# A change to a kernel

A Trainium2 kernel in raw Bass. Each change is traced through the code before it is run; then its result is given, and at the end why.

## The inputs

From the reference program:

~~~python
kernel_name = 'mk_vit_tower_cls_d1_tok_img256_r4_ca5121'
~~~

The reference program's inputs, by name, type and shape:

~~~text
x: float32 [128, 64, 64, 3]
cls_tok: float32 [1, 1, 64]
L0_tok_fc0_w: float32 [3, 32]
L0_tok_fc0_b: float32 [32]
L0_tok_sw0: float32 [32, 32, 20, 20]
L0_tok_cw0: float32 [32, 32]
L0_tok_cb0: float32 [32]
L0_tok_sw1: float32 [32, 32, 20, 20]
L0_tok_cw1: float32 [32, 32]
L0_tok_cb1: float32 [32]
L0_tok_sw2: float32 [32, 32, 20, 20]
L0_tok_cw2: float32 [32, 32]
L0_tok_cb2: float32 [32]
L0_tok_sw3: float32 [32, 32, 20, 20]
L0_tok_cw3: float32 [32, 32]
L0_tok_cb3: float32 [32]
L0_tok_fc1_w: float32 [32, 64]
L0_tok_fc1_b: float32 [64]
L0_tok_fc2_w: float32 [64, 1]
L0_tok_fc2_b: float32 [1]
L0_attn_in_w: float32 [64, 64]
L0_attn_in_b: float32 [64]
L0_attn_ln_g: float32 [64]
L0_attn_ln_b: float32 [64]
L0_attn_inproj_w: float32 [256, 64]
L0_attn_conv_w: float32 [128, 4]
L0_attn_conv_b: float32 [128]
L0_attn_xproj_w: float32 [48, 128]
L0_attn_dtproj_w: float32 [128, 16]
L0_attn_dtproj_b: float32 [128]
L0_attn_A_log: float32 [128, 16]
L0_attn_Dp: float32 [128]
L0_attn_outproj_w: float32 [64, 128]
L0_attn_out_w: float32 [64, 64]
L0_attn_out_b: float32 [64]
L0_attn_oln_g: float32 [64]
L0_attn_oln_b: float32 [64]
L0_ffn_gate_w: float32 [64, 16]
L0_ffn_gate_b: float32 [16]
L0_ffn_w1: float32 [16, 64, 128]
L0_ffn_b1: float32 [16, 128]
L0_ffn_w2: float32 [16, 128, 64]
L0_ffn_b2: float32 [16, 64]
L0_ffn_gamma: float32 [64]
L0_ffn_beta: float32 [64]
~~~

## The kernel

This version passes the check below. Parts that the changes do not touch are left out, as marked.

~~~python
import numpy as np
from contextlib import ExitStack
import concourse.bass as bass
from concourse import mybir
F32 = mybir.dt.float32
ACT = mybir.ActivationFunctionType
ALU = mybir.AluOpType
P = 128
B, H, W, CH, CIN = 128, 64, 64, 32, 3
M = 20
KR = 2 * M
CHUNK = 16
GI = 4
NG = CHUNK // GI
NCHUNK = B // CHUNK
LAYERS = 4
NB = 8
BC = 512
J = 4
KG = M // J
GX = NB * BC
DFT_N = 96
MIX_N = 96
MIX_K = 5
SK = M * 2 * CHUNK
FC1 = 64
def dft_constants():
    k, n = np.arange(M), np.arange(H)
    ang = 2 * np.pi * np.outer(n, k) / H
    cos, sin = np.cos(ang), np.sin(ang)
    fwd_w = np.zeros((P, DFT_N))
    fwd_re, fwd_im = np.zeros((P, DFT_N)), np.zeros((P, DFT_N))
    inv_h = np.zeros((P, P))
    inv_w = np.zeros((P, P))
    a = np.where(k == 0, 1.0, 2.0)
    for b in range(2):
        n0, k0 = 64 * b, KR * b
        fwd_w[n0:n0 + 64, k0:k0 + M] = cos / 8
        fwd_w[n0:n0 + 64, k0 + M:k0 + KR] = -sin / 8
        fwd_re[n0:n0 + 64, k0:k0 + KR:2] = cos / 8
        fwd_re[n0:n0 + 64, k0 + 1:k0 + KR:2] = -sin / 8
        fwd_im[n0:n0 + 64, k0:k0 + KR:2] = sin / 8
        fwd_im[n0:n0 + 64, k0 + 1:k0 + KR:2] = cos / 8
        inv_h[k0:k0 + KR:2, n0:n0 + 64] = cos.T / 8
        inv_h[k0 + 1:k0 + KR:2, n0:n0 + 64] = -sin.T / 8
        inv_w[k0:k0 + M, n0:n0 + 64] = (a * cos / 8).T
        inv_w[k0 + M:k0 + KR, n0:n0 + 64] = (-a * sin / 8).T
    return np.concatenate([fwd_w, fwd_re, fwd_im, inv_h, inv_w, np.eye(P)], 1).astype(np.float32)
def fno_program(nc, t, nchunk=NCHUNK):
    ctx = ExitStack()
    with ctx:
        def sb(name, shape):
            return ctx.enter_context(nc.sbuf_tensor(name, shape, F32))
        def sem(name):
            return ctx.enter_context(nc.semaphore(name))
        consts = sb("dft_consts", [P, 3 * DFT_N + 3 * P])
        fwd_w = consts[:, 0:DFT_N]
        fwd_h = [consts[:, DFT_N:2 * DFT_N], consts[:, 2 * DFT_N:3 * DFT_N]]
        inv_h = consts[:, 3 * DFT_N:3 * DFT_N + P]
        inv_w = consts[:, 3 * DFT_N + P:3 * DFT_N + 2 * P]
        ident = consts[:, 3 * DFT_N + 2 * P:3 * DFT_N + 3 * P]
        fc0_rhs = sb("fc0_rhs", [P, CH * 16])
        pw_rhs = sb("pw_rhs", [P, LAYERS, CH * J])
        dc_bias = sb("dc_bias", [CH, LAYERS, 2 * CHUNK])
# ... lines 65 to 68 left out
        fc2_bias = sb("fc2_bias", [P, 1])
        coords = sb("coords", [P, 2, NB * P])
        mix_w = sb("mix_w", [P, KG * M, P])
        S = sb("S", [P, 2, KG, CHUNK, M, 2])
        D = sb("D", [P, CH, 2 * KR])
        V = sb("V", [P, P, CH])
        x_T = sb("x_T", [P, CH, P])
        x_X = sb("x_X", [P, NG, GX])
        Y = sb("Y", [P, 2 * KR, CH])
        y_flat = Y[:, :, :].rearrange("p k c -> p (k c)")
        rows_out = y_flat[:, 0:NG * BC].rearrange("p (g n) -> p g n", g=NG)
        N_G1 = 8
        g1 = x_T[:, :, :].rearrange("p c n -> p (c n)").rearrange("p (a n) -> p a n", a=N_G1)
        ev = [ctx.enter_context(nc.psum_tensor(f"ev{i}", [P, BC], F32)) for i in range(4)]
        ga = [ctx.enter_context(nc.psum_tensor(f"ga{i}", [P, BC], F32)) for i in range(3)]
        fc2_ps = ctx.enter_context(nc.psum_tensor("fc2_ps", [P, BC], F32))
        N_EV, N_GA = len(ev), len(ga)
        cleared = sem("cleared")
        const_in = sem("const_in")
        bias_ready = sem("bias_ready")
        coords_in = [sem(f"coords_in{i}") for i in range(2)]
        mixw_in = sem("mixw_in")
        ev_ready = sem("ev_ready")
        ev_taken = sem("ev_taken")
        ga_ready = sem("ga_ready")
        ga_taken = sem("ga_taken")
        g1_used = sem("g1_used")
        rows_ready = sem("rows_ready")
        stored = sem("stored")
        TURN_D, INV_T, TURN_X, FWD_W, FWD_H, MIX_T = 5, 8, 8, 8, 2, KG * M // MIX_K
        TURN_V = TURN_S = TURN_X // 2
        EV_FIRST = NG * (TURN_V + FWD_W + FWD_H)
        EV_MID = MIX_T + NG * (TURN_D + INV_T + TURN_V + FWD_W + FWD_H)
        EV_LAST = MIX_T + NG * (TURN_D + INV_T + TURN_V)
        EV_CHUNK = EV_FIRST + (LAYERS - 1) * EV_MID + EV_LAST
        GA_MID = NG * (NB + TURN_S)
        G1_T = 16
        GA_LAST = NG * (NB + TURN_S + G1_T)
        GA_CHUNK = LAYERS * GA_MID + GA_LAST
        def phases(eng, run):
            def chunk_phases(chunk):
                ev_c, ga_c = chunk * EV_CHUNK, chunk * GA_CHUNK
                run("first", chunk, ev_c, ga_c, None)
                with eng.Fori(0, LAYERS - 1) as layer:
                    run("mid", chunk, ev_c + layer * EV_MID + EV_FIRST, ga_c + layer * GA_MID + GA_MID, layer)
                run("last", chunk, ev_c + (EV_FIRST + (LAYERS - 1) * EV_MID), ga_c + LAYERS * GA_MID, LAYERS - 1)
            with eng.Fori(0, nchunk) as chunk:
                chunk_phases(chunk)
        zeroed = [fc0_rhs[:, :], pw_rhs[:, :, :].rearrange("p a b -> p (a b)"),
                  fc2_lhs[:, :, :].rearrange("p a b -> p (a b)"),
                  mix_w[:, :, :].rearrange("p a b -> p (a b)"), D[:, :, :].rearrange("p a b -> p (a b)"),
                  V[:, :, :].rearrange("p a b -> p (a b)"),
# ... lines 121 to 123 left out
        def _(pool):
            for tile in zeroed:
                pool.memset(tile, 0.0).then_inc(cleared, 1)
            pool.memset(coords[:, :, :].rearrange("p a b -> p (a b)"), 1.0).then_inc(cleared, 1)
        once = [(consts[:, :], t["dft"])]
        for h in range(16):
# ... lines 130 to 132 left out
        for l in range(LAYERS):
            for q in range(J):
                once.append((pw_rhs[CH * q:CH * q + CH, l, CH * q:CH * q + CH], t["cw"][l]))
# ... lines 136 to 144 left out
        def _(sp):
            sp.wait_ge(cleared, len(zeroed) + 1)
            sp.nop().then_inc(stored, 16)
            def load_coords(chunk, g):
                sp.dma_start(coords[0:48, g % 2, :], t["coords"][bass.ds(chunk * NG + g, 1), :, :]
                             .rearrange("a p n -> (a p) n")).then_inc(coords_in[g % 2], 16)
            def load_mix(l):
                for j in range(J):
                    sp.dma_start(mix_w[CH * j:CH * j + CH, :, CH * j:CH * j + CH], t["sw"][l * J + j])\
                        .then_inc(mixw_in, 16)
            for g in range(2):
                load_coords(0, g)
            with nc.allow_non_contiguous_dma(reason="small weights, once"):
                for dst, src in once:
                    sp.dma_start(dst, src).then_inc(const_in, 16)
            load_mix(0)
            def chunk_loads(chunk, more):
                for g in range(2, NG):
                    sp.wait_ge(ga_taken, chunk * GA_CHUNK + (g - 2) * (NB + TURN_S) + NB + 1)
                    load_coords(chunk, g)
                if more:
                    for g in range(2):
                        sp.wait_ge(ga_taken, chunk * GA_CHUNK + (g + 2) * (NB + TURN_S) + NB + 1)
                        load_coords(chunk + 1, g)
                for l in range(1, LAYERS):
                    sp.wait_ge(ev_taken, chunk * EV_CHUNK + EV_FIRST + (l - 1) * EV_MID + MIX_T + 1)
                    load_mix(l)
                if more:
                    sp.wait_ge(ev_taken, chunk * EV_CHUNK + EV_FIRST + (LAYERS - 1) * EV_MID + MIX_T + 1)
                    load_mix(0)
                for g in range(NG):
                    sp.wait_ge(rows_ready, chunk * NG + g + 2)
                    rows = t["maps"][bass.ds(chunk * NG + g, 1), :, :].rearrange("a p n -> (a p n)")
                    rows = rows.rearrange("(b i q j w) -> j i q b w", b=2, i=NB, q=4, j=J)
                    for q in range(J):
                        sp.dma_start(rows[q], rows_out[CH * q:CH * q + NB, g, :]
                                     .rearrange("i (q b w) -> i q b w", q=4, b=2)).then_inc(stored, 16)
            if nchunk > 1:
                with sp.Fori(0, nchunk - 1) as chunk:
                    chunk_loads(chunk, True)
            chunk_loads(nchunk - 1, False)
            sp.wait_ge(stored, 16 * J * nchunk * NG + 16)
        @block.tensor
        def _(pe):
            pe.nop().then_inc(g1_used, 1)
            pe.nop().then_inc(g1_used, 1)
            pe.wait_ge(const_in, 16 * len(once))
            pe.wait_ge(bias_ready, 1)
            def run(kind, chunk, ev0, ga0, layer):
                n = {"ev": 0, "ga": 0}
                def ev_tile():
                    i = n["ev"]
                    pe.wait_ge(ev_taken, ev0 + max(i - N_EV + 1, 0) + 1)
                    n["ev"] += 1
                    return ev[i % N_EV]
                def ga_tile():
                    i = n["ga"]
                    pe.wait_ge(ga_taken, ga0 + max(i - N_GA + 1, 0) + 1)
                    n["ga"] += 1
                    return ga[i % N_GA]
                def mix():
                    if kind == "last":
                        pe.wait_ge(mixw_in, (chunk * LAYERS + LAYERS) * (16 * J))
                    else:
                        pe.wait_ge(mixw_in, (chunk * LAYERS + layer + 1) * (16 * J))
                    for i in range(MIX_T):
                        ps = ev_tile()
                        kg, k0 = i // (M // MIX_K), i % (M // MIX_K) * MIX_K
                        for k in range(MIX_K):
                            k1 = min(k0 + k, M - MIX_N // (2 * CHUNK))
                            out = ps[:, MIX_N * k:MIX_N * k + MIX_N]
                            dc = i == 0 and k == 0
                            last = pe.matmul(out, mix_w[:, kg * M + k0 + k, :],
                                             S[:, 0, kg, :, k1:k1 + MIX_N // (2 * CHUNK), :]
                                             .rearrange("p b k r -> p k b r"),
                                             start=True, stop=not dc)
                            if dc:
                                last = pe.matmul(out[:, 0:2 * CHUNK], ident[0:CH, :], dc_bias[:, bass.ds(layer, 1), :]
                                                 .rearrange("p a b -> p (a b)"), start=False, stop=True)
                        last.then_inc(ev_ready, 1)
                def turn_d(g):
                    for i in range(TURN_D):
                        ps = ev_tile()
                        for s in range(4):
                            u = 4 * i + s
                            b_hi, r, kg = u // (2 * KG), (u // KG) % 2, u % KG
                            b0 = g * GI + 2 * b_hi
                            rows = S[:, r, kg, b0:b0 + 2, :, :].rearrange("p b k r -> p (b k r)")
                            last = pe.transpose(ps[0:2 * KR, P * s:P * s + P], rows, ident)
                        last.then_inc(ev_ready, 1)
                def inverse_h(d_at):
                    pe.wait_ge(ev_taken, ev0 + d_at + 1)
                    for i in range(INV_T):
                        ps = ev_tile()
                        for s in range(4):
                            last = pe.matmul(ps[0:2 * KR, P * s:P * s + P], D[:, 4 * i + s, :], inv_h,
                                             start=True, stop=True)
                        last.then_inc(ev_ready, 1)
                    return n["ev"]
                def project_coords(g):
                    pe.wait_ge(coords_in[g % 2], (chunk * (NG // 2) + g // 2 + 1) * 16)
                    for i in range(NB):
                        ps = ga_tile()
                        pe.matmul(ps[:, :], coords[:, g % 2, P * i:P * i + P], fc0_rhs[:, :],
                                  start=True, stop=True).then_inc(ga_ready, 1)
                def inverse_w_and_pointwise(g, v_at):
                    pe.wait_ge(ev_taken, ev0 + v_at + 1)
                    for i in range(NB):
                        ps = ga_tile()
                        v = V[:, 16 * i:16 * i + 16, :].rearrange("p n c -> p (n c)")
                        pe.matmul(ps[:, :], inv_w, v, start=True, stop=False)
                        for q in range(4):
                            col = (4 * i + q) * P
                            last = pe.matmul(ps[:, P * q:P * q + P], x_X[:, g, col:col + P],
                                             pw_rhs[:, bass.ds(layer, 1), :].rearrange("p a n -> p (a n)"),
                                             start=False, stop=q == 3)
                        last.then_inc(ga_ready, 1)
                def turn_x(g):
                    written = n["ga"] - NB
                    for i in range(TURN_X):
                        pe.wait_ge(ga_taken, ga0 + written + i + 2)
                        ps = ga_tile() if i % 2 else ev_tile()
                        for q in range(4):
                            col = (4 * i + q) * P
                            last = pe.transpose(ps[:, P * q:P * q + P], x_X[:, g, col:col + P], ident)
                        last.then_inc(ga_ready if i % 2 else ev_ready, 1)
                    return n["ev"]
                def forward_w():
                    for i in range(FWD_W):
                        ps = ev_tile()
                        for s in range(4):
                            c = 4 * i + s
                            last = pe.matmul(ps[:, DFT_N * s:DFT_N * s + DFT_N],
                                             x_T[:, c, :], fwd_w, start=True, stop=True)
                        last.then_inc(ev_ready, 1)
                    return n["ev"]
                def forward_h(y_at):
                    pe.wait_ge(ev_taken, ev0 + y_at + 1)
                    for b_hi in range(FWD_H):
                        ps = ev_tile()
                        for kg in range(KG):
                            for r in range(2):
                                k0 = KR * b_hi + M * r + J * kg
                                last = pe.matmul(ps[:, DFT_N * kg:DFT_N * kg + DFT_N],
                                                 Y[:, k0:k0 + J, :].rearrange("p j c -> p (j c)"), fwd_h[r],
                                                 start=r == 0, stop=r == 1)
                        last.then_inc(ev_ready, 1)
                def head(g, x_at):
                    ga_base = n["ga"]
                    def fc2(i):
                        pe.wait_ge(ga_taken, ga0 + ga_base + J * i + J + 1)
                        if i == 0:
                            pe.wait_ge(rows_ready, chunk * NG + g + 1)
                        for q in range(J):
                            last = pe.matmul(fc2_ps[CH * q:CH * q + CH, :], fc2_lhs[:, i, :],
                                             g1[:, (J * i + q) % N_G1, :], start=i == 0, stop=i == NB // 2 - 1)
                        last.then_inc(g1_used, 1)
                    for i in range(NB // 2):
                        pe.wait_ge(ev_taken, ev0 + x_at - TURN_V + i + 2)
                        pe.wait_ge(ga_taken, ga0 + ga_base - TURN_S + i + 2)
                        for q in range(J):
                            ps = ga_tile()
                            r = CH * q
                            for half in range(2):
                                col = BC * (2 * i + half)
                                last = pe.matmul(ps[FC1 * half:FC1 * half + FC1, :], fc1_w[r:r + CH, :],
                                                 x_X[r:r + CH, g, col:col + BC], start=True, stop=True)
                            last.then_inc(ga_ready, 1)
                        if i >= 1:
                            fc2(i - 1)
                    fc2(NB // 2 - 1)
# ... lines 316 to 341 left out
        def _(dve):
# ... lines 343 to 349 left out
            def run(kind, chunk, ev0, ga0, layer):
                n = {"ev": 0}
                def ev_tile():
                    i = n["ev"]
                    dve.wait_ge(ev_ready, ev0 + i + 1)
                    n["ev"] += 1
                    return ev[i % N_EV]
                def take(dst, src):
                    dve.tensor_copy(dst, src).then_inc(ev_taken, 1)
                def mix():
                    for i in range(MIX_T):
                        ps = ev_tile()
                        kg, k0 = i // (M // MIX_K), i % (M // MIX_K) * MIX_K
                        z = ps[:, 0:MIX_K * MIX_N].rearrange("p (k n b r) -> p k n b r", k=MIX_K, r=2, b=CHUNK)
                        s = S[:, :, kg, :, k0:k0 + MIX_K, :].rearrange("p s b k r -> p s k b r")
                        own = [min(k0 + k, M - MIX_N // (2 * CHUNK)) for k in range(MIX_K)]
                        own = [k0 + k - own[k] for k in range(MIX_K)]
                        runs = [(0, MIX_K, 0)] if own[-1] == 0 else \
                            [(0, MIX_K - 2, 0), (MIX_K - 2, MIX_K - 1, 1), (MIX_K - 1, MIX_K, 2)]
                        for a, e, n_own in runs:
                            zz, ss = z[:, a:e, n_own], s[:, :, a:e]
                            dve.tensor_scalar(ss[:, 1, :, :, 1], zz[:, :, :, 0], -1.0, None, ALU.mult)
                            dve.tensor_copy(ss[:, 1, :, :, 0], zz[:, :, :, 1])
                            ins = dve.tensor_copy(ss[:, 0], zz)
                        ins.then_inc(ev_taken, 1)
                def turn_d():
                    for i in range(TURN_D):
                        take(D[0:2 * KR, :, 16 * i:16 * i + 16],
                             ev_tile()[0:2 * KR, :].rearrange("p (k c) -> p c k", c=CH))
                def inverse_h():
                    for i in range(INV_T):
                        take(V[0:2 * KR, :, 4 * i:4 * i + 4], ev_tile()[0:2 * KR, :].rearrange("p (c n) -> p n c", n=P))
                def turn_x(g):
                    for i in range(0, TURN_X, 2):
                        take(x_X[:, g, BC * i:BC * i + BC], ev_tile()[:, :])
                def forward_w():
                    for i in range(FWD_W):
                        ps = ev_tile()
                        take(Y[:, :, 4 * i:4 * i + 4],
                             ps[:, 0:4 * DFT_N].rearrange("p (c k) -> p k c", k=DFT_N)[:, 0:2 * KR, :])
                def forward_h(g):
                    for b_hi in range(FWD_H):
                        ps = ev_tile()
                        b0 = g * GI + 2 * b_hi
                        take(S[:, 0, :, b0:b0 + 2, :, :].rearrange("p g b k r -> p g (b k r)"),
                             ps[:, 0:KG * DFT_N].rearrange("p (g n) -> p g n", n=DFT_N)[:, :, 0:2 * KR])
                def maps(g):
                    dve.wait_ge(g1_used, chunk * (NG * J) + J * (g + 1) + 2)
                    dve.tensor_scalar(rows_out[:, g, :], fc2_ps[:, :], fc2_bias[:, :], None, ALU.add)\
                        .then_inc(rows_ready, 1)
                if kind != "first":
# ... lines 401 to 420 left out
        def _(act):
            act.wait_ge(const_in, 16 * len(once))
            act.nop().then_inc(ga_taken, 1)
            def run(kind, chunk, ev0, ga0, layer):
                n = 0
                for g in range(NG):
                    for i in range(NB):
                        act.wait_ge(ga_ready, ga0 + n + 1)
                        f = ACT.Copy if kind == "first" else ACT.Gelu
                        x_new = act.activation(x_X[:, g, BC * i:BC * i + BC], ga[n % N_GA][:, :], f)
                        if kind != "last":
                            x_new = act.activation(x_T[:, :, 16 * i:16 * i + 16],
                                                   ga[n % N_GA][:, :].rearrange("p (n c) -> p c n", c=CH), f)
                        x_new.then_inc(ga_taken, 1)
                        n += 1
                    for i in range(1, TURN_X, 2):
                        act.wait_ge(ga_ready, ga0 + n + 1)
                        act.activation(x_X[:, g, BC * i:BC * i + BC], ga[n % N_GA][:, :], ACT.Copy)\
                            .then_inc(ga_taken, 1)
                        n += 1
                    if kind == "last":
                        for m in range(G1_T):
                            act.wait_ge(ga_ready, ga0 + n + 1)
                            act.wait_ge(g1_used, chunk * (NG * J) + J * g + m // J + 1)
                            act.activation(g1[:, m % N_G1, :], ga[n % N_GA][:, :], ACT.Gelu, bias=fc1_bias[:, :])\
                                .then_inc(ga_taken, 1)
                            n += 1
            phases(act, run)
DM, DI, DS, DTR, DC, WS = 64, 128, 16, 16, 4, 32
SEQ = H + 1
BLK = 2048
NBLK = B * H // BLK
TAIL = B
NTOK = B * SEQ
SUB = 1024
NE, FF = 16, 128
EPS = 1e-5
BF16 = mybir.dt.bfloat16
U32 = mybir.dt.uint32
def token_program(nc, t):
    ctx = ExitStack()
    with ctx:
        def sb(name, shape, dt=F32):
            return ctx.enter_context(nc.sbuf_tensor(name, shape, dt))
        padded = []
        def wide(name, cols):
            tile = sb(name, [P, cols])
            padded.append(tile[:, :])
            return tile, tile[0:DM, :]
        table = {}
        def sem(name, per_block=0):
            table[name] = (ctx.enter_context(nc.semaphore(name)), per_block)
            return name
# ... lines 474 to 482 left out
        def column(name, n, src):
            return load(name, [n, 1], src.rearrange("(p a) -> p a", a=1))
        ident = load("t_ident", [P, P], t["dft"][:, 3 * DFT_N + 2 * P:3 * DFT_N + 3 * P])
# ... lines 486 to 498 left out
        A = load("A", [DI, DS], t["A_log"])
# ... lines 500 to 514 left out
        h0_all, h0 = wide("h0", BLK)
# ... lines 516 to 541 left out
        psA = ctx.enter_context(nc.psum_tensor("psA", [P, BLK], F32))
        psB = ctx.enter_context(nc.psum_tensor("psB", [P, BLK], F32))
        N_ZERO = 5 + len(padded)
        NSUB = BLK // SUB
        NS_ALL = NSUB * DS
        NTL = BLK // BC
        weights_in, zeroed = sem("weights_in"), sem("zeroed")
# ... lines 549 to 590 left out
        CHAIN = 34
# ... lines 592 to 598 left out
        def stand_alone(eng):
            eng.nop().then_inc(S_(wait_passed), 1)
# ... lines 601 to 615 left out
        def S_(name):
            return table[name][0]
        def cut(w):
            return [(c, min(BC, w - c)) for c in range(0, w, BC)]
# ... lines 620 to 626 left out
        def _(pool):
            pool.nop().then_inc(S_(raw_free), 1)
            pool.memset(eps[:, :], EPS).then_inc(S_(zeroed), 1)
            for d in decay:
                pool.memset(d[:, :], 0.0).then_inc(S_(zeroed), 1)
            pool.memset(parts[:, :], 0.0).then_inc(S_(zeroed), 1)
            for tile in padded:
                pool.memset(tile, 0.0).then_inc(S_(zeroed), 1)
            pool.memset(sel[:, :, :].rearrange("p a b -> p (a b)"), 0.0).then_inc(S_(zeroed), 1)
        @block.sync
        def _(sp):
            sp.wait_ge(S_(zeroed), N_ZERO)
            with nc.allow_non_contiguous_dma(reason="small weights, once"):
                for dst, src in loads:
                    sp.dma_start(dst[tuple(slice(None) for _ in dst.shape)], src).then_inc(S_(weights_in), 16)
                sp.dma_start(gate_b[:, :], t["gate_b"].rearrange("(a e) -> a e", a=1).to_broadcast([P, NE]))\
                    .then_inc(S_(weights_in), 16)
            sp.nop().then_inc(S_(stored), 16)
            gpb = B // GI // NBLK
            def body(blk, w, win):
                if w == BLK:
                    sp.wait_ge(S_(raw_free), blk + 1)
                    src = t["maps"][bass.ds(blk * gpb, gpb), :, :].rearrange("g p n -> (g p n)")
                    sp.dma_start(raw[:, :, :], src.rearrange("(j n w) -> n j w", n=P, w=W)).then_inc(S_(maps_in), 16)
                sp.wait_ge(S_(out_ready), blk + 2)
                sp.dma_start(t["out"][:, bass.ds(blk * BLK, w)], nrm[:, 0:w]).then_inc(S_(stored), 16)
            blocks(sp, body)
            sp.wait_ge(S_(stored), 16 * (NBLK + 2))
# ... lines 655 to 957 left out
def lay_out(x):
# ... lines 959 to 961 left out
    sw = np.stack([f[f"L0_tok_sw{i}"] for i in range(LAYERS)])
    sw = sw.reshape(LAYERS, CH, CH, M, KG, J).transpose(0, 5, 1, 4, 3, 2).reshape(LAYERS * J, CH, KG * M, CH)
    out = {
# ... lines 965 to 971 left out
        "iota": np.tile(np.arange(NE, dtype=np.float32), (P, 1)),
# ... lines 973 to 984 left out
def declare(nc, arrays):
    return {k: nc.dram_tensor(f"in_{k}", v.shape, mybir.dt.from_np(v.dtype), kind="ExternalInput").ap()
            for k, v in arrays.items()}
def kernel(**inputs):
# ... lines 989 to 993 left out
    t["maps"] = nc.dram_tensor("maps", (B // GI, P, P), F32).ap()
    t["out"] = nc.dram_tensor("out", (DM, NTOK), F32, kind="ExternalOutput").ap()
# ... lines 996 to 1004 left out
~~~

## The check

Each version is built for the chip and then run in the instruction-level simulator with its race detector on. The run must end, and the outputs must be finite and agree with the reference within bounds. A version can fail by a data race, a semaphore race, a deadlock, NaN or inf, wrong values, a read of memory that it has not written, or a refusal by the build. The simulator fills memory that was never written with NaN and refuses most reads of bytes that still belong to an earlier tile.

## Change 1, to the kernel above

~~~diff
--- before.py
+++ after.py
@@ -20,10 +20,11 @@
 KG = M // J
 GX = NB * BC
 DFT_N = 96
-MIX_N = 96
-MIX_K = 5
-SK = M * 2 * CHUNK
+MIX_N = 2 * CHUNK
+MIX_K = M // 2
+FWD_C = [(0, 12), (12, 24), (24, CH)]
 FC1 = 64
+HALF = 64
 def dft_constants():
     k, n = np.arange(M), np.arange(H)
     ang = 2 * np.pi * np.outer(n, k) / H
@@ -56,20 +57,21 @@
         consts = sb("dft_consts", [P, 3 * DFT_N + 3 * P])
         fwd_w = consts[:, 0:DFT_N]
         fwd_h = [consts[:, DFT_N:2 * DFT_N], consts[:, 2 * DFT_N:3 * DFT_N]]
-        inv_h = consts[:, 3 * DFT_N:3 * DFT_N + P]
-        inv_w = consts[:, 3 * DFT_N + P:3 * DFT_N + 2 * P]
+        inv_h = sb("inv_h", [P, H])
+        inv_w = sb("inv_w", [P, W])
         ident = consts[:, 3 * DFT_N + 2 * P:3 * DFT_N + 3 * P]
         fc0_rhs = sb("fc0_rhs", [P, CH * 16])
-        pw_rhs = sb("pw_rhs", [P, LAYERS, CH * J])
+        pw_all = sb("pw_all", [P, LAYERS, HALF])
+        pw_rhs = sb("pw_rhs", [P, HALF])
         dc_bias = sb("dc_bias", [CH, LAYERS, 2 * CHUNK])
         cb_raw = sb("cb_raw", [CH, LAYERS])
         fc1_w = sb("fc1_w", [P, FC1])
         fc1_bias = sb("fc1_bias", [P, 1])
         fc2_lhs = sb("fc2_lhs", [P, NB // 2, CH])
         fc2_bias = sb("fc2_bias", [P, 1])
-        coords = sb("coords", [P, 2, NB * P])
-        mix_w = sb("mix_w", [P, KG * M, P])
-        S = sb("S", [P, 2, KG, CHUNK, M, 2])
+        coords = sb("coords", [P, NB * P])
+        mix_w = sb("mix_w", [P, KG * M, HALF])
+        S = sb("S", [P, 2, KG, CHUNK, HALF])
         D = sb("D", [P, CH, 2 * KR])
         V = sb("V", [P, P, CH])
         x_T = sb("x_T", [P, CH, P])
@@ -80,26 +82,26 @@
         N_G1 = 8
         g1 = x_T[:, :, :].rearrange("p c n -> p (c n)").rearrange("p (a n) -> p a n", a=N_G1)
         ev = [ctx.enter_context(nc.psum_tensor(f"ev{i}", [P, BC], F32)) for i in range(4)]
-        ga = [ctx.enter_context(nc.psum_tensor(f"ga{i}", [P, BC], F32)) for i in range(3)]
-        fc2_ps = ctx.enter_context(nc.psum_tensor("fc2_ps", [P, BC], F32))
+        ga = [ctx.enter_context(nc.psum_tensor(f"ga{i}", [P, BC], F32)) for i in range(4)]
         N_EV, N_GA = len(ev), len(ga)
         cleared = sem("cleared")
         const_in = sem("const_in")
         bias_ready = sem("bias_ready")
-        coords_in = [sem(f"coords_in{i}") for i in range(2)]
+        coords_in = sem("coords_in")
         mixw_in = sem("mixw_in")
         ev_ready = sem("ev_ready")
         ev_taken = sem("ev_taken")
         ga_ready = sem("ga_ready")
         ga_taken = sem("ga_taken")
         g1_used = sem("g1_used")
+        wait_passed = sem("fno_wait_passed")
         rows_ready = sem("rows_ready")
         stored = sem("stored")
-        TURN_D, INV_T, TURN_X, FWD_W, FWD_H, MIX_T = 5, 8, 8, 8, 2, KG * M // MIX_K
+        TURN_D, INV_T, TURN_X, FWD_W, FWD_H, MIX_T = 5, 8, 8, 2 * len(FWD_C), 2, KG * M // MIX_K
         TURN_V = TURN_S = TURN_X // 2
         EV_FIRST = NG * (TURN_V + FWD_W + FWD_H)
         EV_MID = MIX_T + NG * (TURN_D + INV_T + TURN_V + FWD_W + FWD_H)
-        EV_LAST = MIX_T + NG * (TURN_D + INV_T + TURN_V)
+        EV_LAST = MIX_T + NG * (TURN_D + INV_T + TURN_V + 1)
         EV_CHUNK = EV_FIRST + (LAYERS - 1) * EV_MID + EV_LAST
         GA_MID = NG * (NB + TURN_S)
         G1_T = 16
@@ -114,25 +116,29 @@
                 run("last", chunk, ev_c + (EV_FIRST + (LAYERS - 1) * EV_MID), ga_c + LAYERS * GA_MID, LAYERS - 1)
             with eng.Fori(0, nchunk) as chunk:
                 chunk_phases(chunk)
-        zeroed = [fc0_rhs[:, :], pw_rhs[:, :, :].rearrange("p a b -> p (a b)"),
+        zeroed = [fc0_rhs[:, :], pw_all[:, :, :].rearrange("p a b -> p (a b)"),
                   fc2_lhs[:, :, :].rearrange("p a b -> p (a b)"),
                   mix_w[:, :, :].rearrange("p a b -> p (a b)"), D[:, :, :].rearrange("p a b -> p (a b)"),
-                  V[:, :, :].rearrange("p a b -> p (a b)"),
+                  S[:, :, :, :, :].rearrange("p a g b k -> p (a g b k)"), V[:, :, :].rearrange("p a b -> p (a b)"),
                   dc_bias[:, :, :].rearrange("p a b -> p (a b)")]
         block = ctx.enter_context(nc.Block())
         @block.gpsimd
         def _(pool):
             for tile in zeroed:
                 pool.memset(tile, 0.0).then_inc(cleared, 1)
-            pool.memset(coords[:, :, :].rearrange("p a b -> p (a b)"), 1.0).then_inc(cleared, 1)
+            pool.memset(coords[:, :], 1.0).then_inc(cleared, 1)
         once = [(consts[:, :], t["dft"])]
+        for b in range(2):
+            once.append((inv_h[H * b:H * b + KR, :], t["dft"][0:KR, 3 * DFT_N:3 * DFT_N + H]))
+            once.append((inv_w[W * b:W * b + KR, :], t["dft"][0:KR, 3 * DFT_N + P:3 * DFT_N + P + W]))
         for h in range(16):
             once.append((fc0_rhs[3 * h:3 * h + 3, CH * h:CH * h + CH], t["fc0_w"]))
         once.append((fc0_rhs[48:49, :].rearrange("p (h c) -> p h c", c=CH),
                      t["fc0_b"].rearrange("(a x c) -> a x c", a=1, x=1).to_broadcast([1, 16, CH])))
         for l in range(LAYERS):
             for q in range(J):
-                once.append((pw_rhs[CH * q:CH * q + CH, l, CH * q:CH * q + CH], t["cw"][l]))
+                n2 = q % 2
+                once.append((pw_all[CH * q:CH * q + CH, l, CH * n2:CH * n2 + CH], t["cw"][l]))
             once.append((cb_raw[:, l:l + 1], t["cb"][l].rearrange("(c a) -> c a", a=1)))
         for q in range(J):
             once.append((fc1_w[CH * q:CH * q + CH, :], t["fc1_w"]))
@@ -146,26 +152,25 @@
             sp.wait_ge(cleared, len(zeroed) + 1)
             sp.nop().then_inc(stored, 16)
             def load_coords(chunk, g):
-                sp.dma_start(coords[0:48, g % 2, :], t["coords"][bass.ds(chunk * NG + g, 1), :, :]
-                             .rearrange("a p n -> (a p) n")).then_inc(coords_in[g % 2], 16)
+                sp.dma_start(coords[0:48, :], t["coords"][bass.ds(chunk * NG + g, 1), :, :]
+                             .rearrange("a p n -> (a p) n")).then_inc(coords_in, 16)
             def load_mix(l):
                 for j in range(J):
-                    sp.dma_start(mix_w[CH * j:CH * j + CH, :, CH * j:CH * j + CH], t["sw"][l * J + j])\
+                    j2 = j % 2
+                    sp.dma_start(mix_w[CH * j:CH * j + CH, :, CH * j2:CH * j2 + CH], t["sw"][l * J + j])\
                         .then_inc(mixw_in, 16)
-            for g in range(2):
-                load_coords(0, g)
+            load_coords(0, 0)
             with nc.allow_non_contiguous_dma(reason="small weights, once"):
                 for dst, src in once:
                     sp.dma_start(dst, src).then_inc(const_in, 16)
             load_mix(0)
             def chunk_loads(chunk, more):
-                for g in range(2, NG):
-                    sp.wait_ge(ga_taken, chunk * GA_CHUNK + (g - 2) * (NB + TURN_S) + NB + 1)
+                for g in range(1, NG):
+                    sp.wait_ge(ga_taken, chunk * GA_CHUNK + (g - 1) * (NB + TURN_S) + NB + 1)
                     load_coords(chunk, g)
                 if more:
-                    for g in range(2):
-                        sp.wait_ge(ga_taken, chunk * GA_CHUNK + (g + 2) * (NB + TURN_S) + NB + 1)
-                        load_coords(chunk + 1, g)
+                    sp.wait_ge(ga_taken, chunk * GA_CHUNK + (NG - 1) * (NB + TURN_S) + NB + 1)
+                    load_coords(chunk + 1, 0)
                 for l in range(1, LAYERS):
                     sp.wait_ge(ev_taken, chunk * EV_CHUNK + EV_FIRST + (l - 1) * EV_MID + MIX_T + 1)
                     load_mix(l)
@@ -175,9 +180,9 @@
                 for g in range(NG):
                     sp.wait_ge(rows_ready, chunk * NG + g + 2)
                     rows = t["maps"][bass.ds(chunk * NG + g, 1), :, :].rearrange("a p n -> (a p n)")
-                    rows = rows.rearrange("(b i q j w) -> j i q b w", b=2, i=NB, q=4, j=J)
+                    rows = rows.rearrange("(b a i q n w) -> a n i q b w", b=2, a=2, i=NB, q=4, n=2)
                     for q in range(J):
-                        sp.dma_start(rows[q], rows_out[CH * q:CH * q + NB, g, :]
+                        sp.dma_start(rows[q // 2, q % 2], rows_out[CH * q:CH * q + NB, g, :]
                                      .rearrange("i (q b w) -> i q b w", q=4, b=2)).then_inc(stored, 16)
             if nchunk > 1:
                 with sp.Fori(0, nchunk - 1) as chunk:
@@ -186,7 +191,6 @@
             sp.wait_ge(stored, 16 * J * nchunk * NG + 16)
         @block.tensor
         def _(pe):
-            pe.nop().then_inc(g1_used, 1)
             pe.nop().then_inc(g1_used, 1)
             pe.wait_ge(const_in, 16 * len(once))
             pe.wait_ge(bias_ready, 1)
@@ -202,6 +206,20 @@
                     pe.wait_ge(ga_taken, ga0 + max(i - N_GA + 1, 0) + 1)
                     n["ga"] += 1
                     return ga[i % N_GA]
+                def ev_pair():
+                    i = n["ev"]
+                    pe.wait_ge(ev_taken, ev0 + max(i - N_EV + 2, 0) + 1)
+                    n["ev"] += 2
+                    passed()
+                    return [ev[i % N_EV], ev[(i + 1) % N_EV]]
+                def ga_pair():
+                    i = n["ga"]
+                    pe.wait_ge(ga_taken, ga0 + max(i - N_GA + 2, 0) + 1)
+                    n["ga"] += 2
+                    passed()
+                    return [ga[i % N_GA], ga[(i + 1) % N_GA]]
+                def passed():
+                    pe.nop().then_inc(wait_passed, 1)
                 def mix():
                     if kind == "last":
                         pe.wait_ge(mixw_in, (chunk * LAYERS + LAYERS) * (16 * J))
@@ -209,60 +227,74 @@
                         pe.wait_ge(mixw_in, (chunk * LAYERS + layer + 1) * (16 * J))
                     for i in range(MIX_T):
                         ps = ev_tile()
+                        passed()
                         kg, k0 = i // (M // MIX_K), i % (M // MIX_K) * MIX_K
                         for k in range(MIX_K):
-                            k1 = min(k0 + k, M - MIX_N // (2 * CHUNK))
-                            out = ps[:, MIX_N * k:MIX_N * k + MIX_N]
-                            dc = i == 0 and k == 0
-                            last = pe.matmul(out, mix_w[:, kg * M + k0 + k, :],
-                                             S[:, 0, kg, :, k1:k1 + MIX_N // (2 * CHUNK), :]
-                                             .rearrange("p b k r -> p k b r"),
-                                             start=True, stop=not dc)
-                            if dc:
-                                last = pe.matmul(out[:, 0:2 * CHUNK], ident[0:CH, :], dc_bias[:, bass.ds(layer, 1), :]
-                                                 .rearrange("p a b -> p (a b)"), start=False, stop=True)
+                            for jj in range(2):
+                                h = slice(HALF * jj, HALF * jj + HALF)
+                                last = pe.matmul(ps[h, MIX_N * k:MIX_N * k + MIX_N], mix_w[h, kg * M + k0 + k, :],
+                                                 S[h, 0, kg, :, 2 * (k0 + k):2 * (k0 + k) + 2], start=True, stop=True)
+                            if i == 0 and k == 0:
+                                last = pe.matmul(ps[:, 0:MIX_N], ident[0:CH, :], dc_bias[:, bass.ds(layer, 1), :]
+                                                 .rearrange("p a b -> p (a b)"), start=False, stop=True,
+                                                 skip_group_check=True)
                         last.then_inc(ev_ready, 1)
                 def turn_d(g):
                     for i in range(TURN_D):
                         ps = ev_tile()
                         for s in range(4):
                             u = 4 * i + s
-                            b_hi, r, kg = u // (2 * KG), (u // KG) % 2, u % KG
-                            b0 = g * GI + 2 * b_hi
-                            rows = S[:, r, kg, b0:b0 + 2, :, :].rearrange("p b k r -> p (b k r)")
-                            last = pe.transpose(ps[0:2 * KR, P * s:P * s + P], rows, ident)
+                            bc, r, kg = u // (2 * KG), (u // KG) % 2, u % KG
+                            b0 = g * GI + 2 * bc
+                            rows = S[:, r, kg, b0:b0 + 2, :].rearrange("p b k -> p (b k)")
+                            last = pe.transpose(ps[:, P * s:P * s + P], rows, ident)
                         last.then_inc(ev_ready, 1)
                 def inverse_h(d_at):
                     pe.wait_ge(ev_taken, ev0 + d_at + 1)
-                    for i in range(INV_T):
-                        ps = ev_tile()
-                        for s in range(4):
-                            last = pe.matmul(ps[0:2 * KR, P * s:P * s + P], D[:, 4 * i + s, :], inv_h,
-                                             start=True, stop=True)
-                        last.then_inc(ev_ready, 1)
+                    for i in range(0, INV_T, 2):
+                        pair = ev_pair()
+                        for s in range(8):
+                            for bp, ps in enumerate(pair):
+                                r = HALF * bp
+                                for bc in range(2):
+                                    last = pe.matmul(ps[HALF * bc:HALF * bc + KR, H * s:H * s + H],
+                                                     D[r:r + KR, 4 * i + s, KR * bc:KR * bc + KR], inv_h[r:r + KR, :],
+                                                     start=True, stop=True)
+                                if s == 7:
+                                    last.then_inc(ev_ready, 1)
                     return n["ev"]
                 def project_coords(g):
-                    pe.wait_ge(coords_in[g % 2], (chunk * (NG // 2) + g // 2 + 1) * 16)
+                    pe.wait_ge(coords_in, (chunk * NG + g + 1) * 16)
                     for i in range(NB):
                         ps = ga_tile()
-                        pe.matmul(ps[:, :], coords[:, g % 2, P * i:P * i + P], fc0_rhs[:, :],
+                        at = NB // 2 * (i % 2) + i // 2
+                        pe.matmul(ps[:, :], coords[:, P * at:P * at + P], fc0_rhs[:, :],
                                   start=True, stop=True).then_inc(ga_ready, 1)
                 def inverse_w_and_pointwise(g, v_at):
                     pe.wait_ge(ev_taken, ev0 + v_at + 1)
-                    for i in range(NB):
-                        ps = ga_tile()
-                        v = V[:, 16 * i:16 * i + 16, :].rearrange("p n c -> p (n c)")
-                        pe.matmul(ps[:, :], inv_w, v, start=True, stop=False)
-                        for q in range(4):
-                            col = (4 * i + q) * P
-                            last = pe.matmul(ps[:, P * q:P * q + P], x_X[:, g, col:col + P],
-                                             pw_rhs[:, bass.ds(layer, 1), :].rearrange("p a n -> p (a n)"),
-                                             start=False, stop=q == 3)
-                        last.then_inc(ga_ready, 1)
+                    for i in range(NB // 2):
+                        pair = ga_pair()
+                        for bp in range(2):
+                            for bc, ps in enumerate(pair):
+                                r, n0 = HALF * bc, H * bp + 16 * i
+                                pe.matmul(ps[HALF * bp:HALF * bp + HALF, :], inv_w[r:r + KR, :],
+                                          V[r:r + KR, n0:n0 + 16, :].rearrange("p n c -> p (n c)"),
+                                          start=True, stop=True)
+                        for s in range(8):
+                            for bc, ps in enumerate(pair):
+                                r = HALF * bc
+                                for bp in range(2):
+                                    col = (8 * i + s) * P + HALF * bp
+                                    last = pe.matmul(ps[HALF * bp:HALF * bp + HALF, HALF * s:HALF * s + HALF],
+                                                     x_X[r:r + HALF, g, col:col + HALF], pw_rhs[r:r + HALF, :],
+                                                     start=False, stop=True, skip_group_check=True)
+                                if s == 7:
+                                    last.then_inc(ga_ready, 1)
                 def turn_x(g):
                     written = n["ga"] - NB
                     for i in range(TURN_X):
-                        pe.wait_ge(ga_taken, ga0 + written + i + 2)
+                        pe.wait_ge(ga_taken, ga0 + written + 2 * (i // 2) + 3)
+                        passed()
                         ps = ga_tile() if i % 2 else ev_tile()
                         for q in range(4):
                             col = (4 * i + q) * P
@@ -270,40 +302,53 @@
                         last.then_inc(ga_ready if i % 2 else ev_ready, 1)
                     return n["ev"]
                 def forward_w():
-                    for i in range(FWD_W):
-                        ps = ev_tile()
-                        for s in range(4):
-                            c = 4 * i + s
-                            last = pe.matmul(ps[:, DFT_N * s:DFT_N * s + DFT_N],
-                                             x_T[:, c, :], fwd_w, start=True, stop=True)
-                        last.then_inc(ev_ready, 1)
+                    for c0, c1 in FWD_C:
+                        pair = ev_pair()
+                        for c in range(c0, c1):
+                            for bp, ps in enumerate(pair):
+                                r = HALF * bp
+                                for bc in range(2):
+                                    last = pe.matmul(ps[HALF * bc:HALF * bc + HALF, KR * (c - c0):KR * (c - c0) + KR],
+                                                     x_T[r:r + HALF, c, HALF * bc:HALF * bc + HALF],
+                                                     fwd_w[r:r + HALF, KR * bp:KR * bp + KR], start=True, stop=True)
+                                if c == c1 - 1:
+                                    last.then_inc(ev_ready, 1)
                     return n["ev"]
                 def forward_h(y_at):
                     pe.wait_ge(ev_taken, ev0 + y_at + 1)
-                    for b_hi in range(FWD_H):
-                        ps = ev_tile()
+                    pair = ev_pair()
+                    for bp in range(2):
                         for kg in range(KG):
                             for r in range(2):
-                                k0 = KR * b_hi + M * r + J * kg
-                                last = pe.matmul(ps[:, DFT_N * kg:DFT_N * kg + DFT_N],
-                                                 Y[:, k0:k0 + J, :].rearrange("p j c -> p (j c)"), fwd_h[r],
-                                                 start=r == 0, stop=r == 1)
-                        last.then_inc(ev_ready, 1)
+                                for bc, ps in enumerate(pair):
+                                    p0 = HALF * bc
+                                    col = KR * (KG * bp + kg)
+                                    for jj in range(2):
+                                        k0 = KR * bp + M * r + J * kg + 2 * jj
+                                        last = pe.matmul(ps[HALF * jj:HALF * jj + HALF, col:col + KR],
+                                                         Y[p0:p0 + HALF, k0:k0 + 2, :].rearrange("p j c -> p (j c)"),
+                                                         fwd_h[r][p0:p0 + HALF, KR * bc:KR * bc + KR],
+                                                         start=r == 0, stop=r == 1)
+                                    if bp == 1 and kg == KG - 1 and r == 1:
+                                        last.then_inc(ev_ready, 1)
                 def head(g, x_at):
                     ga_base = n["ga"]
+                    fc2_ps = ev_tile()
+                    passed()
                     def fc2(i):
                         pe.wait_ge(ga_taken, ga0 + ga_base + J * i + J + 1)
-                        if i == 0:
-                            pe.wait_ge(rows_ready, chunk * NG + g + 1)
+                        passed()
                         for q in range(J):
                             last = pe.matmul(fc2_ps[CH * q:CH * q + CH, :], fc2_lhs[:, i, :],
                                              g1[:, (J * i + q) % N_G1, :], start=i == 0, stop=i == NB // 2 - 1)
-                        last.then_inc(g1_used, 1)
+                        last.then_inc(g1_used if i < NB // 2 - 1 else ev_ready, 1)
                     for i in range(NB // 2):
                         pe.wait_ge(ev_taken, ev0 + x_at - TURN_V + i + 2)
                         pe.wait_ge(ga_taken, ga0 + ga_base - TURN_S + i + 2)
+                        passed()
                         for q in range(J):
                             ps = ga_tile()
+                            passed()
                             r = CH * q
                             for half in range(2):
                                 col = BC * (2 * i + half)
@@ -359,44 +404,40 @@
                 def mix():
                     for i in range(MIX_T):
                         ps = ev_tile()
+                        if i == 0:
+                            dve.tensor_copy(pw_rhs[:, :], pw_all[:, bass.ds(layer, 1), :].rearrange("p a n -> p (a n)"))
                         kg, k0 = i // (M // MIX_K), i % (M // MIX_K) * MIX_K
-                        z = ps[:, 0:MIX_K * MIX_N].rearrange("p (k n b r) -> p k n b r", k=MIX_K, r=2, b=CHUNK)
-                        s = S[:, :, kg, :, k0:k0 + MIX_K, :].rearrange("p s b k r -> p s k b r")
-                        own = [min(k0 + k, M - MIX_N // (2 * CHUNK)) for k in range(MIX_K)]
-                        own = [k0 + k - own[k] for k in range(MIX_K)]
-                        runs = [(0, MIX_K, 0)] if own[-1] == 0 else \
-                            [(0, MIX_K - 2, 0), (MIX_K - 2, MIX_K - 1, 1), (MIX_K - 1, MIX_K, 2)]
-                        for a, e, n_own in runs:
-                            zz, ss = z[:, a:e, n_own], s[:, :, a:e]
-                            dve.tensor_scalar(ss[:, 1, :, :, 1], zz[:, :, :, 0], -1.0, None, ALU.mult)
-                            dve.tensor_copy(ss[:, 1, :, :, 0], zz[:, :, :, 1])
-                            ins = dve.tensor_copy(ss[:, 0], zz)
-                        ins.then_inc(ev_taken, 1)
+                        z = ps[:, 0:MIX_K * MIX_N].rearrange("p (k b r) -> p b k r", k=MIX_K, r=2)
+                        s = S[:, :, kg, :, 2 * k0:2 * (k0 + MIX_K)].rearrange("p s b (k r) -> p s b k r", r=2)
+                        dve.tensor_scalar(s[:, 1, :, :, 1], z[:, :, :, 0], -1.0, None, ALU.mult)
+                        dve.tensor_copy(s[:, 1, :, :, 0], z[:, :, :, 1])
+                        take(s[:, 0], z)
                 def turn_d():
                     for i in range(TURN_D):
-                        take(D[0:2 * KR, :, 16 * i:16 * i + 16],
-                             ev_tile()[0:2 * KR, :].rearrange("p (k c) -> p c k", c=CH))
+                        take(D[:, :, 16 * i:16 * i + 16], ev_tile()[:, :].rearrange("p (k c) -> p c k", c=CH))
                 def inverse_h():
                     for i in range(INV_T):
-                        take(V[0:2 * KR, :, 4 * i:4 * i + 4], ev_tile()[0:2 * KR, :].rearrange("p (c n) -> p n c", n=P))
+                        bp, c0 = i % 2, 8 * (i // 2)
+                        take(V[0:HALF + KR, H * bp:H * bp + H, c0:c0 + 8],
+                             ev_tile()[0:HALF + KR, :].rearrange("p (c n) -> p n c", n=H))
                 def turn_x(g):
                     for i in range(0, TURN_X, 2):
                         take(x_X[:, g, BC * i:BC * i + BC], ev_tile()[:, :])
                 def forward_w():
-                    for i in range(FWD_W):
-                        ps = ev_tile()
-                        take(Y[:, :, 4 * i:4 * i + 4],
-                             ps[:, 0:4 * DFT_N].rearrange("p (c k) -> p k c", k=DFT_N)[:, 0:2 * KR, :])
+                    for c0, c1 in FWD_C:
+                        for bp in range(2):
+                            take(Y[:, KR * bp:KR * bp + KR, c0:c1],
+                                 ev_tile()[:, 0:KR * (c1 - c0)].rearrange("p (c k) -> p k c", k=KR))
                 def forward_h(g):
-                    for b_hi in range(FWD_H):
-                        ps = ev_tile()
-                        b0 = g * GI + 2 * b_hi
-                        take(S[:, 0, :, b0:b0 + 2, :, :].rearrange("p g b k r -> p g (b k r)"),
-                             ps[:, 0:KG * DFT_N].rearrange("p (g n) -> p g n", n=DFT_N)[:, :, 0:2 * KR])
+                    for bc in range(2):
+                        b0 = g * GI + 2 * bc
+                        take(S[:, 0, :, b0:b0 + 2, 0:KR].rearrange("p g b k -> p b g k"),
+                             ev_tile()[:, 0:2 * KG * KR].rearrange("p (b g k) -> p b g k", b=2, g=KG))
                 def maps(g):
-                    dve.wait_ge(g1_used, chunk * (NG * J) + J * (g + 1) + 2)
-                    dve.tensor_scalar(rows_out[:, g, :], fc2_ps[:, :], fc2_bias[:, :], None, ALU.add)\
-                        .then_inc(rows_ready, 1)
+                    dve.tensor_scalar(rows_out[:, g, :], ev_tile()[:, :], fc2_bias[:, :], None, ALU.add)\
+                        .then_inc(ev_taken, 1)
+                    dve.wait_ge(ev_taken, ev0 + n["ev"] + 1)
+                    dve.nop().then_inc(rows_ready, 1)
                 if kind != "first":
                     mix()
                     turn_d()
@@ -425,11 +466,14 @@
                 n = 0
                 for g in range(NG):
                     for i in range(NB):
-                        act.wait_ge(ga_ready, ga0 + n + 1)
+                        act.wait_ge(ga_ready, ga0 + 2 * (n // 2) + 2)
                         f = ACT.Copy if kind == "first" else ACT.Gelu
-                        x_new = act.activation(x_X[:, g, BC * i:BC * i + BC], ga[n % N_GA][:, :], f)
+                        bc, h0 = i % 2, 16 * (i // 2)
+                        blocks = x_X[:, g, 2 * BC * (i // 2):2 * BC * (i // 2) + 2 * BC]
+                        x_new = act.activation(blocks.rearrange("p (s a n) -> p s a n", s=8, a=2)[:, :, bc, :],
+                                               ga[n % N_GA][:, :].rearrange("p (s n) -> p s n", s=8), f)
                         if kind != "last":
-                            x_new = act.activation(x_T[:, :, 16 * i:16 * i + 16],
+                            x_new = act.activation(x_T[:, :, H * bc + h0:H * bc + h0 + 16],
                                                    ga[n % N_GA][:, :].rearrange("p (n c) -> p c n", c=CH), f)
                         x_new.then_inc(ga_taken, 1)
                         n += 1
@@ -441,7 +485,10 @@
                     if kind == "last":
                         for m in range(G1_T):
                             act.wait_ge(ga_ready, ga0 + n + 1)
-                            act.wait_ge(g1_used, chunk * (NG * J) + J * g + m // J + 1)
+                            if m // J == 1:
+                                act.wait_ge(rows_ready, chunk * NG + g + 1)
+                            else:
+                                act.wait_ge(g1_used, chunk * (NG * (J - 1)) + (J - 1) * g + max(m // J - 1, 0) + 1)
                             act.activation(g1[:, m % N_G1, :], ga[n % N_GA][:, :], ACT.Gelu, bias=fc1_bias[:, :])\
                                 .then_inc(ga_taken, 1)
                             n += 1
~~~

### Trace

**Step 1. Hunks in order.**
- Constants: `MIX_N`=32, `MIX_K`=10, `FWD_C` and `HALF` are new.
- Buffers: separate `inv_h`/`inv_w`; `pw_all` plus `pw_rhs`; `coords` single; `mix_w` 64 columns; `S` padded to 64.
- PSUM and semaphores: `ga` has four banks, `fc2_ps` moves into `ev`, `coords_in` is single, `fno_wait_passed` is new. `FWD_W`=6, `EV_LAST` gains NG.
- Pool and SP: `S` is zeroed; extra `once` loads; coords waits; store rearrange.
- PE: pairs, 64-row tiles, new `mix`, `turn_d`, `inverse_h`, `project_coords`, pointwise, `turn_x`, `forward_w`, `forward_h`, `head`.
- DVE: copy into `pw_rhs`, new takes, `maps` through `ev`.
- ACT: pair waits, new layouts, g1 waits.

**Step 2. Counts.** MIX_T = 5*20/10 = 10. EV_FIRST = 4*(4+6+2) = 48, EV_MID = 10+4*25 = 110, EV_LAST = 10+4*18 = 82. PE `forward_w` issues three pairs and DVE takes 3*2. `forward_h` issues one pair and DVE takes two. `inverse_h` issues four pairs for eight takes. `head` adds one tile and `maps` takes one. The counts agree.

**Step 3. Slot reuse.** `ev_pair` at i=4 uses banks 0 and 1 and waits for ev0+2+1, that is tiles 0 and 1 taken beside the base of one. At i=10 it uses banks 2 and 3 and needs tiles up to 7: max(10-4+2)=8 taken. `ga_pair` has the same form with N_GA=4. For `ga_tile` at i=4 the wait is ga0+2, tile 0 taken. Eight PSUM banks in all, as before.

**Step 4. Space and initialization.** `S` grows by 2*5*16*24*4 = 15360 B, `mix_w` shrinks by 25600 B and `coords` by 4096 B; the total falls. `inv_h` and `inv_w` receive rows 0–39 and 64–103 from `once`, and matmuls read exactly `[r:r+KR]`. Transposes read S columns 40..63; S is memset and SP waits `len(zeroed) + 1` before the loads that `const_in` counts.

**Step 5. Data layout, inverse.** `turn_d` transposes (b k) of 2*64 to D partitions 64*bp+k; D free index is 4u+j = 40bc+20r+4kg+j, maximum 79. `inverse_h` at i=0,s=0: D[0:40, 0, 0:40] gives ps[0:40, 0:64]. The last uses c = 4*6+7 = 31. V receives partition 64bc+kx, free 64bp+h. `inv_w` gives bank bc, partitions 64bp+w, columns (h,c). The pointwise product writes columns 64s = (2 h, 32 c), matching ACT's `(s a n)` write at 128s+64bc. Consistent.

**Step 6. Forward.** `x_T` has partition 64bp+w and free 64bc+h. `forward_w` gives bank bp, partition 64bc+h; widths 12*40 = 480, 480 and 320 fit 512. `forward_h` uses k0 = 40bp+20r+4kg+2jj; the last is 40+20+16+2 = 78, so 78:80 fits. Its column 40*(5bp+kg) ends at 400. Between r=0 and r=1 no other start touches those quadrants of that bank, so the partial sum survives.

**Step 7. Is the image order right?** `at = NB // 2 * (i % 2) + i // 2` puts the old low image bit in bc, while the old high bit stays on the partition as bp. The true image is therefore 2*bp+bc, although S stores it at 2*bc+bp. The store's `(b a i q n w)` has b=bp outermost and a=bc, giving 2*bp+bc. Row h = 8i+2q+n matches columns (s', bp, w). It closes.

**Step 8. x_X hazards.** ACT writes all partitions of one half-block while the other bank's matmuls might read partitions 64–127. `act.wait_ge(ga_ready, ga0 + 2 * (n // 2) + 2)` waits for both banks. The per-group counts 12 and 28 are even, so pairs stay aligned. `turn_x` waits written+3 at i=0,1 and written+9 at i=7, all eight blocks.

**Step 9. g1 and maps.** Three `g1_used` increments per group plus one base. m=0 waits 3g+1; m=8 waits 3g+2, `fc2(0)` done; m=12 waits 3g+3, `fc2(1)` done. m=4 needs the preceding `fc2(3)`, shown by `rows_ready` at chunk*NG+g+1. The `maps` nop follows a wait on its own tensor op's count n+1, so it does not run ahead. The order of `maps` against other DVE takes sits in omitted lines; their printed counts agree.

**Step 10. Loads.** Coords g=1 waits for ga_taken 9, all eight projections of g=0; g=3 waits 33. Only one load is in flight on `coords_in`. `pw_rhs` is rewritten after mix tile 0's `ev_ready`, later than all earlier pointwise matmuls. PE reads it only after the later `v_at` takes.

**Step 11. Does DVE read unwritten PSUM?** `ev_tile()[0:HALF + KR, :]` includes partitions 40–63, which M=40 matmuls leave alone. Four `turn_x` tiles of the first phase wrote all 512 columns of all four banks. The Trainium skill's PSUM page says a start clears bits, not data. Those V rows are not used by `inv_w`. Finite and harmless.

**Step 12. Row tiles in one bank.** Pairs give row halves separate banks. In `mix`, jj=0 and jj=1 share a bank but use partitions 0–63 and 64–127; different quadrants were measured clean (PSUM page). The bias matmul is less comfortable: `ident[0:CH, :]` has 32 rows at partition 0 and writes all quadrants of columns 0:32, right after jj=1 wrote partitions 64–127 from rows 64–127. Could these collide? The PSUM page measures the collision for different row tiles "of one tiling mode"; here the shapes are 64x64 and 32x128. The TensorE page has matmuls starting and ending in program order. The Trainium skill does not say that differing modes collide. The doubt remains open. In value it is right: the bits of columns 0:32 are set, and the sum accumulates before k=1's start, which clears only bits.

**Step 13. Weighing.** Counts, layouts and hazards close. The riskiest new access is the bias matmul across both row halves in one bank. In its favour stand program-order completion and the differing tiling modes; if anything fails, it would be a PSUM race there. The forecast is a pass, with that reservation.

Verdict before the run: it passes the check (chance of passing: 64 in 100).

### Result

The version passed the check. It also gave the right result on a Trainium2 chip.

## Why change 1 passed

A near version failed with a semaphore race:

~~~text
SemaphoreRace: DVE (I-7817) increments semaphore 106:ev_taken from 419 to 420 and is not ordered after PE (I-5470)'s wait for it >= 419, which can be met by DVE (I-7804) (incremented it to 417), DVE (I-7808) (incremented it to 418), DVE (I-7812) (incremented it to 419) and also by DVE (I-7804) (incremented it to 417), DVE (I-7808) (incremented it to 418) and this update: on hardware the wait may pass after either.
~~~

From that version to this one:

~~~diff
--- before.py
+++ after.py
@@ -436,6 +436,7 @@
                 def maps(g):
                     dve.tensor_scalar(rows_out[:, g, :], ev_tile()[:, :], fc2_bias[:, :], None, ALU.add)\
-                        .then_inc(rows_ready, 1)
-                    dve.nop().then_inc(ev_taken, 1)
+                        .then_inc(ev_taken, 1)
+                    dve.wait_ge(ev_taken, ev0 + n["ev"] + 1)
+                    dve.nop().then_inc(rows_ready, 1)
                 if kind != "first":
                     mix()
~~~

The easiest break is in `maps`. The fc2 result now lives in an `ev` bank, so one DVE read must release that bank on `ev_taken` and also announce the row on `rows_ready`. The original kernel had a separate `fc2_ps`, and its `maps` only raised `rows_ready`.

In the near version the tensor op raised `rows_ready`, and `dve.nop().then_inc(ev_taken, 1)` raised the shared count. The PSUM page gives the deciding rule: a nop's increment waits only for earlier instructions to be dispatched, while an engine-attached increment fires on completion. The nop could therefore count before an earlier DVE op had finished. The message shows this: PE (I-5470) waits for 419, and either I-7812 or the later update I-7817 can supply the last count. The message does not name I-7817's opcode, but the repair changes only `maps`, and that nop is the only `ev_taken` update it replaces.

Here `tensor_scalar` itself carries `.then_inc(ev_taken, 1)`, so every printed tile release in `run` is attached to a DVE engine op. The nop now feeds only `rows_ready`, and only after `dve.wait_ge(ev_taken, ev0 + n["ev"] + 1)`, which is the full count including this read and the base. It therefore marks the row written and `fc2(3)` consumed, as SP, and ACT at `m // J == 1`, require. The simulator and the chip both passed.

The trace in hindsight. The forecast was right. Step 9 decided it: the `rows_ready` nop waits for its own tensor op's count. It did not name the other half, that `ev_taken` rides on the tensor op.

Step 12 is false in "different quadrants were measured clean (PSUM page)" as applied to two matmuls: the clean runs paired two different engines. For TensorE row tiles, the page measures a collision in one bank × quadrant and quotes AWS against sharing a bank at the same time.

The bias doubt in step 12 is settled for this program only: it passed in the simulator and on the chip. Step 9 left the `maps` order to omitted lines.

To carry over. When a result moves into a shared ring of PSUM banks, check that the ring's release count is raised by the engine instruction that reads the bank, or by an update ordered after that read and after the increments counted before it; a nop may signal another semaphore only after a wait or an explicit drain that covers that instruction's completion.
